# A change to a kernel

A Trainium2 kernel in Tile. Each change is traced through the code before it is run; then its result is given, and at the end why.

## The inputs

From the reference program:

~~~python
kernel_name = 'mk_cond_resid_d2_seqx_r2_fb6e60'
~~~

The reference program's inputs, by name, type and shape:

~~~text
x: float32 [8, 512, 512]
cond_1024: float32 [8, 512]
L0_cond_Wx: float32 [512, 2048]
L0_cond_Wh: float32 [512, 2048]
L0_cond_b: float32 [2048]
L1_cond_conv_b: float32 [512]
L1_cond_Wp: float32 [512, 128]
L1_cond_bp: float32 [128]
L1_cond_Ws: float32 [512, 64]
L1_cond_bs: float32 [64]
L1_cond_A_log: float32 [64]
L1_cond_dt_log: float32 [64]
L1_cond_Wo: float32 [64, 512]
L1_cond_bo: float32 [512]
~~~

## The kernel

This version passes the check below. Lines that stand in the diff are not repeated here, as marked.

~~~python
from contextlib import ExitStack
import concourse.bass as bass
import concourse.tile as tile
from concourse import mybir
# ... lines 5 to 10 stand in the diff
ALU = mybir.AluOpType
AX = mybir.AxisListType
PSUM = bass.MemoryType.PSUM
# ... lines 14 to 34 stand in the diff
        self.free = {i: -10 for i in range(len(banks))}
    def add(self, eng, fn, deps=(), after=-1, gap=1, take=None, give=None, cost=1):
        k = self.n
        self.n += 1
        self.q[eng].append((k, fn, tuple(d for d in deps if d is not None), after, gap, take, give, cost))
        return k
    def _try(self, eng, step, room=1e9):
        q = self.q[eng]
        if not q:
            return 0
        k, fn, deps, after, gap, take, give, cost = q[0]
        if step is not None and step <= after or cost > room:
            return 0
        for d in deps:
            if d not in self.done or (step is not None and self.done[d] + gap > step):
                return 0
        if take is not None:
            ok = [i for i, f in self.free.items() if step is None or f < step]
            if not ok:
                return 0
            i = min(ok, key=lambda i: self.free[i])
            take["i"], take["b"] = i, self.banks[i]
            del self.free[i]
        q.pop(0)
        fn()
        self.done[k] = -10 if step is None else step
        if give is not None:
            self.free[give["i"]] = self.done[k]
# ... lines 63 to 69 stand in the diff
        while any([more(e) and self._try(e, None) for e in engs]):
            pass
@with_exitstack
def lstm_conv_ssm_kernel(ctx: ExitStack, tc: tile.TileContext, xT, condT, wx, wh, brow, cbp, wpp, bpp,
                         wsp, bsp, alogp, dtlogp, wop, bop, outT):
    nc = tc.nc
    T = xT.shape[2]
    NBLK = T // BLK
    l1blocks = [(i * BLK, BLK, PK) for i in range(NBLK - 2)]
    l1blocks += [(T - 64, 32, PK), (T - 32, 16, 4), (T - 16, 8, 4), (T - 8, 8, 2)]
    v, s, pe, sp = nc.vector, nc.scalar, nc.tensor, nc.sync
    cp = ctx.enter_context(tc.tile_pool(name="cp", bufs=1))
# ... lines 82 to 89 stand in the diff
            n *= d
        a = wraw[0:parts, slot, off:off + n]
        if len(shape) == 2:
            a = a.rearrange("p (a b) -> p a b", a=shape[0])
        elif len(shape) == 3:
            a = a.rearrange("p (a b c) -> p a b c", a=shape[0], b=shape[1])
        return a
    ms = tc.manual_schedule()
    ms.__enter__()
    def const(src, name, q=sp):
        t = cp.tile(list(src.shape), F32, name=name)
        q.dma_start(t, src)
        return t
    def load_x(n, t0=0, t1=BLK):
        if n < NBLK:
            sp.dma_start(xbuf[n % 4][:, :, t0 * NB:t1 * NB],
                         xT[:, :, n * BLK + t0:n * BLK + t1, :].rearrange("p k t b -> p k (t b)"))
# ... lines 107 to 159 stand in the diff
    for t in x2b:
        pool.memset(t, 0.0)
    hln2 = cp.tile([128, 1], F32, name="hln2")
    v.memset(hln2, LN2 / 2)
    half = cp.tile([128, 1], F32, name="half")
    v.memset(half, 0.5)
    def softplus_act(a, e, x):
        s.activation(e, a, AF.Exp, scale=-1.0)
        s.activation(a, a, AF.Tanh, scale=0.5, bias=hln2[0:64])
        s.activation(x, a, AF.Square, scale=-0.5, bias=half[0:64])
    def softplus_dve(a, e, x, r, p):
        return [lambda: v.tensor_scalar(p, x, SC4[4], SC4[3], op0=ALU.mult, op1=ALU.add),
                lambda: v.scalar_tensor_tensor(e, a, 1.0, e, op0=ALU.add, op1=ALU.mult),
                lambda: v.tensor_tensor(p, p, x, op=ALU.mult),
                lambda: v.scalar_tensor_tensor(p, p, SC4[2], x, op0=ALU.add, op1=ALU.mult),
                lambda: v.scalar_tensor_tensor(p, p, SC4[1], x, op0=ALU.add, op1=ALU.mult),
                lambda: v.scalar_tensor_tensor(p, p, SC4[0], e, op0=ALU.add, op1=ALU.mult),
                lambda: v.tensor_tensor(r, r, p, op=ALU.add)]
    dect = {}
    for L in sorted(set(L for _, L, _ in l1blocks)):
        dect[L] = cp.tile([64, NB, L], F32, name=f"dect{L}")
        v.memset(dect[L], 0.0)
    carry = cp.tile([64, NB], F32, name="carry")
    v.memset(carry, 0.0)
    sp2 = [cp.tile([64, 2], F32, name=f"sp2{i}") for i in range(5)]
    s.activation(sp2[0], al2, AF.Abs)
    softplus_act(*sp2[0:3])
    dt = sp2[3][:, 1:2]
    dec = cp.tile([64, 1], F32, name="dec")
    decay = [lambda: v.tensor_scalar(sp2[3], al2, 0.0, None, op0=ALU.max), *softplus_dve(*sp2),
             lambda: v.tensor_tensor(dec, sp2[3][:, 0:1], dt, op=ALU.mult),
             lambda: v.tensor_scalar(dec, dec, -1.0, 1.0, op0=ALU.mult, op1=ALU.add)]
# ... lines 192 to 263 stand in the diff
    v.tensor_reduce(m1, cond.rearrange("p k b -> p (k b)"), AX.X, ALU.max, apply_absolute_value=True)
    pe.transpose(fps[0][0:1, 0:128], m1, ident)
    eb = cp.tile([1, 1], F32, name="eb")
    ones = cp.tile([1, 128], F32, name="ones")
    v.memset(ones, 1.0)
# ... lines 269 to 377 stand in the diff
        N = L * NB
        A = t0 + L - 1
        X, Xp = x2b[i % 3], x2b[(i + 2) % 3]
        H0 = 7 * NB
        Lp = l1blocks[i - 1][1] if i else 0
        p1 = hist[-1] if i else {}
        p2 = hist[-2] if i > 1 else {}
        me = {}
        hist.append(me)
        u, ab, rl, C, o = lt[i % 2]
        unit, cost = max(N / 128, 1), N / 1000 + 0.14
        kk = 1
        free = hist[-4].get("out") if i > 2 else None
        halo = None
        if i:
            halo = fl.add("al", lambda: s.activation(X[:, :, 0:H0], Xp[:, :, Lp * NB:Lp * NB + H0], AF.Copy),
                          deps=(p1["x2"], free), after=A)
        x2 = []
        for k in range(0, 4, kk):
            def f(k=k):
                v.scalar_tensor_tensor(X[:, k:k + kk, H0:H0 + N],
                                       hb[n % 2][:, k:k + kk, r0:r0 + L, :].rearrange("p k t b -> p k (t b)"), 0.5,
                                       xbuf[n % 4][:, k:k + kk, r0 * NB:r0 * NB + N], op0=ALU.mult, op1=ALU.add)
            x2 += [fl.add("dve", f, deps=(free,), after=A, cost=kk * cost)] * kk
        me["x2"] = x2[-1]
        cvd = {}
        for j in range(8):
            for k in range(pk, 4):
                def f(k=k, j=j):
                    src = X[:, k, j * NB:j * NB + N]
                    if j:
                        v.scalar_tensor_tensor(cv[:, k, 0:N], src, cond[:, k, j:j + 1], cv[:, k, 0:N],
                                               op0=ALU.mult, op1=ALU.add)
                    elif pk:
                        s.activation(cv[:, k, 0:N], src, AF.Copy, scale=cond[:, k, 0:1])
                    else:
                        s.activation(cv[:, k, 0:N], src, AF.Identity, bias=cb[:, k:k + 1], scale=cond[:, k, 0:1])
                deps = (halo, x2[k], p1.get("proj")) if j == 0 else (cvd[k],) if j == 1 else ()
                cvd[k] = fl.add("dve" if j else "al", f, after=A, deps=deps, cost=cost)
        bk = {}
        for k in range(4):
            def f(k=k, bk=bk):
                pe.matmul(bk["b"][0:64, 0:N], ws[:, k], X[:, k, H0:H0 + N], start=k == 0, stop=k == 3)
            last = fl.add("pl", f, deps=(x2[k], p2.get("u")), after=A, take=bk if k == 0 else None, cost=unit)
# ... lines 422 to 428 stand in the diff
                pe.matmul(bk["b"][:, 0:N], w_, r_, start=m == 0, stop=m == len(mms) - 1)
            last = fl.add("pl", f, deps=deps, after=A, take=None if m else bk, cost=unit)
        me["proj"] = last
        b = bpc if pk else bp
        def act1(bk=bk):
            s.activation(ab[:, 0:N], bk["b"][0:64, 0:N], AF.Abs, bias=b[0:64])
            s.activation(rl[:, 0:N], bk["b"][0:64, 0:N], AF.Relu, bias=b[0:64])
        def act2(bk=bk):
            softplus_act(ab[:, 0:N], e[:, 0:N], x[:, 0:N])
            s.activation(C[:, 0:N], bk["b"][64:128, 0:N], AF.Tanh, bias=b[64:128])
        last = fl.add("al2", act1, deps=(last, p2.get("wo")), gap=0)
        last = fl.add("al2", act2, deps=(last, p1.get("y")), give=bk)
        for f in softplus_dve(ab[:, 0:N], e[:, 0:N], x[:, 0:N], rl[:, 0:N], w[:, 0:N]):
            fl.add("d2", f, deps=(last,), cost=cost)
        def tb(a):
            return a[:, 0:N].rearrange("p (t b) -> p t b", b=NB)
        def bt(a):
            return a[:, 0:N].rearrange("p (b t) -> p t b", b=NB)
        me["u"] = fl.add("d2", lambda: v.scalar_tensor_tensor(bt(e), tb(rl), dt, tb(u), op0=ALU.mult, op1=ALU.mult),
                         cost=cost)
        fl.add("d2", lambda: v.scalar_tensor_tensor(bt(e)[:, 0], carry, dec, bt(e)[:, 0],
                                                    op0=ALU.mult, op1=ALU.add), cost=0.18)
        fl.add("d2", lambda: v.tensor_tensor_scan(w[:, 0:N], dect[L].rearrange("p b t -> p (b t)"), e[:, 0:N], 0.0,
                                                  op0=ALU.mult, op1=ALU.add), cost=1.6 * cost)
        fl.add("d2", lambda: v.tensor_copy(carry, bt(w)[:, L - 1]), cost=0.1)
        me["y"] = y = fl.add("d2", lambda: v.tensor_tensor(tb(C), tb(C), bt(w), op=ALU.mult), cost=1.3 * cost)
        kb = min(2 * NT // N, 4)
        for k0 in range(0, 4, kb):
            bk = {}
            for k in range(k0, k0 + kb):
                def f(k=k, bk=bk):
                    pe.matmul(bk["b"][:, k % kb * N:k % kb * N + N], wo[:, k], C[:, 0:N], start=True, stop=True)
                me["wo"] = last = fl.add("pl2", f, deps=(y,), take=None if k % kb else bk, cost=unit)
            for k in range(k0, k0 + kb):
                def g(k=k, bk=bk):
                    v.scalar_tensor_tensor(o[:, k, 0:N], bk["b"][:, k % kb * N:k % kb * N + N], bo[:, k:k + 1],
                                           X[:, k, H0:H0 + N], op0=ALU.add, op1=ALU.add)
# ... lines 466 to 482 stand in the diff
            self.u = st.tile([128, 2, 16], F32, tag=f"u{h}", name=f"u{t}_{h}")
            self.tc = st.tile([128, 16], F32, tag=f"tc{h}", name=f"tc{t}_{h}", bufs=4)
        def T(self):
            v.transpose(self.Z.rearrange("p g r -> p (g r)"), self.P)
        def t(self):
            v.transpose(self.Zo.rearrange("p g r -> p (g r)"), self.Po)
        def a(self):
            o = self.o
            v.tensor_tensor(self.zp[:, 0:48].rearrange("p (g b) -> p g b", b=8),
                            self.Z[:, :, o:o + 8], self.Z[:, :, o + 8:o + 16], op=ALU.add)
        def b(self):
            o = self.o
            pool.tensor_tensor(self.zo.rearrange("p (g b) -> p g b", b=8),
                            self.Zo[:, :, o:o + 8], self.Zo[:, :, o + 8:o + 16], op=ALU.add)
        def g(self):
            s.activation(self.G[:, 0:48], self.zp[:, 0:48], AF.Tanh, scale=self.inv)
# ... lines 499 to 506 stand in the diff
            s.activation(self.tc, self.zp[:, 48:64], AF.Tanh, scale=0.5)
        def p(self):
            s.activation(self.Gn[:, 64:80], self.zp[:, 48:64], AF.Copy)
        def i(self):
            v.scalar_tensor_tensor(self.S[:, :, 0:8], r8(self.G[:, 48:64]), 1.0, r8(self.tc), op0=ALU.add, op1=ALU.mult)
        def m(self):
            v.scalar_tensor_tensor(self.hf, r8(self.G[:, 48:64]), 1.0, r8(self.tc), op0=ALU.add, op1=ALU.mult)
        def l(self):
# ... lines 515 to 521 stand in the diff
    for t in range(T):
        n, r = divmod(t, BLK)
# ... lines 524 to 531 stand in the diff
        if t:
            h_mm(t, PE_ORDER[0])
        ch = {"A": Chain(t, 0), "B": Chain(t, 1)}
        for op in ORDER.split():
            if op == "H":
                if t:
                    h_mm(t, PE_ORDER[1])
# ... lines 539 to 554 stand in the diff
                    got = fl.pop("xd", t, left) or fl.pop("d2", t, left) or fl.pop("dve", t, left)
                    left -= got
                    if not got:
                        break
# ... lines 559 to 574 stand in the diff
        nl1 += 1
    fl.drain(("al2", "d2", "d2", "d2", "pl", "pl", "dve", "al"))
    fl.drain()
    assert not any(fl.q.values())
    ms.__exit__(None, None, None)
def layout(x, cond, Wx, Wh, b, cb, Wp, bp, Ws, bs, Al, dl, Wo, bo):
    import numpy as np
# ... lines 582 to 589 stand in the diff
    gb = b.reshape(4, 4, 4, 32)
    wx = np.stack([gx[:, :, g, :, k, :] for g, k in zip(order, chunk)], 3).reshape(128, 4, 4, 512)
    wh = np.stack([gh[:, :, g, :, k, :] for g, k in zip(order, chunk)], 3).reshape(128, 4, 4, 512)
    bb = np.zeros((2, 32, 16, 32), np.float32)
    for n, (g, k) in enumerate(zip(order, chunk)):
        bb[:, 4 * (g != 3):4 * (g != 3) + 4, n] = gb[g, :, k, :]
    bb = bb.reshape(64, 512)
    xT = rows(x.transpose(2, 1, 0).reshape(512, T * 8)).reshape(128, 4, T, 8)
    cT = rows(cond.T)
    wo = Wo.reshape(64, 4, 4, 32).transpose(0, 2, 1, 3).reshape(64, 4, 128)
    c1 = lambda a: np.ascontiguousarray(a.reshape(-1, 1))
    d = dict(xT=xT, condT=cT, wx=wx, wh=wh, brow=bb, cb=rows(cb)[:, :, 0], wp=rows(Wp), bp=c1(bp),
             ws=rows(Ws), bs=c1(bs), alog=c1(Al), dtlog=c1(dl), wo=wo, bo=rows(bo)[:, :, 0])
    return {k: np.ascontiguousarray(a) for k, a in d.items()}
def unlayout(o, T):
    import numpy as np
    return np.ascontiguousarray(o.reshape(4, 32, 4, T, 8).transpose(4, 3, 0, 2, 1).reshape(8, T, 512))
def kernel(x, cond_1024, L0_cond_Wx, L0_cond_Wh, L0_cond_b, L1_cond_conv_b, L1_cond_Wp, L1_cond_bp,
           L1_cond_Ws, L1_cond_bs, L1_cond_A_log, L1_cond_dt_log, L1_cond_Wo, L1_cond_bo):
    import numpy as _np
    import concourse.bacc as _bacc
    import concourse.tile as _tile
    from concourse import mybir as _mybir
    from concourse.bass_utils import run_bass_kernel_spmd as _run
    ins = layout(*(_np.asarray(a) for a in (
        x, cond_1024, L0_cond_Wx, L0_cond_Wh, L0_cond_b, L1_cond_conv_b, L1_cond_Wp, L1_cond_bp,
        L1_cond_Ws, L1_cond_bs, L1_cond_A_log, L1_cond_dt_log, L1_cond_Wo, L1_cond_bo)))
    T = x.shape[1]
    nc = _bacc.Bacc("TRN2", target_bir_lowering=False, num_devices=1)
    arrays, args = {}, []
    for name, a in ins.items():
        arrays[f"in_{name}_dram"] = a
        args.append(nc.dram_tensor(f"in_{name}_dram", a.shape, _mybir.dt.from_np(a.dtype), kind="ExternalInput").ap())
    args.append(nc.dram_tensor("out_0_dram", (128, 4, T, 8), F32, kind="ExternalOutput").ap())
    with _tile.TileContext(nc) as tc:
        lstm_conv_ssm_kernel(tc, *args)
    r = _run(nc, [arrays], core_ids=[0])
    return unlayout(r.results[0]["out_0_dram"], T)
~~~

## The check

Each version is built for the chip and then run in the instruction-level simulator with its race detector on. The run must end, and the outputs must be finite and agree with the reference within bounds. A version can fail by a data race, a semaphore race, a deadlock, NaN or inf, wrong values, a read of memory that it has not written, or a refusal by the build. The simulator fills memory that was never written with NaN and refuses most reads of bytes that still belong to an earlier tile. Tile gives a tile its slot at its first write; tiles of one tag take their slots in the order in which the code first writes them, while other ready work may be reordered; a deadlock over slots is found when the kernel is built.

## Change 1, to the kernel above

~~~diff
--- before.py
+++ after.py
@@ -5,6 +5,7 @@
 from concourse.masks import make_identity
 from concourse._compat import with_exitstack
 F16 = mybir.dt.float16
+BF16 = mybir.dt.bfloat16
 F32 = mybir.dt.float32
 I32 = mybir.dt.int32
 AF = mybir.ActivationFunctionType
@@ -14,21 +15,21 @@
 NB = 8
 BLK = 32
 NT = BLK * NB
+XB = 16
 EXP1 = float(1 << 23)
-FMAX = 65504.0
-ORDER = "TA aA gA TB H tA bA aB vA tB X cA gB bB oA vB cB kA iA mA pA oB lA kB iB pB mB lB f q E"
-PE_ORDER = ("A0h A0l A1h A1l B0h A2h A2l A3h A3l B0l B1h B1l B2h B2l B3h B3l",
-            "a0h a0l a1h a1l a2h a2l a3h a3l b0h b0l b1h b1l b2h b2l b3h b3l")
-COLS = {"A": (0, 192), "b": (192, 256), "B": (256, 448), "a": (448, 512)}
+ORDER = "TA tA H aA gA bA TB X vA oA aB gB cA tB kA pA bB oB vB iA mA cB lA kB pB iB mB lB f q R E"
+PE_ORDER = ("A0 A1 B0h A2 A3 B0l B1 B2 B3", "b0 b1 b2 b3")
+COLS = {"A": (64, 320), "B": (320, 512), "b": (0, 64)}
 DUMMY = 4
+ROOM = 6
 FILL = 0.8
-PK = 2
+PK = 1
 TAILD = 14
 LN2 = 0.6931471805599453
 SC4 = (0.50000000196943715, 0.16666578983769903, 0.10006213430882915, 0.06990354708447671, 0.07043664317052891)
 class Filler:
     def __init__(self, banks):
-        self.q = {q: [] for q in ("po", "xa", "xd", "pl2", "d2", "al2", "pl", "dve", "al", "sp")}
+        self.q = {q: [] for q in ("xp", "xa", "xd", "pl2", "d2", "al2", "pl", "dve", "al", "sp")}
         self.done = {}
         self.n = 0
         self.banks = banks
@@ -63,7 +64,7 @@
         return cost
     def pop(self, eng, step, room=1e9):
         return self._try(eng, step, room)
-    def drain(self, engs=("po", "xa", "xd", "al2", "d2", "d2", "d2", "pl2", "pl2", "pl", "pl", "dve", "al", "sp"),
+    def drain(self, engs=("xp", "xa", "xd", "al2", "d2", "d2", "d2", "pl2", "pl2", "pl", "pl", "dve", "al", "sp"),
               upto=None):
         def more(e):
             return self.q[e] and (upto is None or self.q[e][0][0] <= upto)
@@ -82,8 +83,9 @@
     st = ctx.enter_context(tc.tile_pool(name="st", bufs=2))
     pp = ctx.enter_context(tc.tile_pool(name="pp", bufs=1, space=PSUM))
     xbuf = [cp.tile([128, 4, NT], F32, name=f"x{i}") for i in range(4)]
-    wb = [[cp.tile([128, 4, 4, 512], F16, name=f"w{m}{p}") for p in "hl"] for m in "hx"]
-    wraw = cp.tile([128, 8, 2048], F32, name="wraw")
+    wb = [cp.tile([128, 4, 4, 512], F16, name=f"wh{p}") for p in "hl"]
+    wraw = cp.tile([128, 4, 2048], F32, name="wraw")
+    wxr = cp.tile([128, 4, 2048], F32, name="wxr")
     def carve(slot, off, shape, parts=128):
         n = 1
         for d in shape:
@@ -107,53 +109,54 @@
     seen = cp.tile([128, 1], F32, name="seen")
     v.memset(seen, 0.0)
     s.activation(seen, seen, AF.Tanh)
-    seq = [(0, 0), (1, 0), (1, 1), (1, 2), (1, 3), (0, 1), (0, 2), (0, 3)]
+    seenv, seenp = cp.tile([128, 1], F32, name="seenv"), cp.tile([128, 1], F32, name="seenp")
+    seq = [(1, 0), (0, 0), (1, 1), (1, 2), (1, 3), (0, 1), (0, 2), (0, 3)]
     for c, (m, k) in enumerate(seq):
-        sp.dma_start(wraw[:, c], (wh, wx)[m][:, k].rearrange("p q c -> p (q c)"))
+        for a in ((0, 1024), (1024, 2048)) if c == 7 else ((0, 2048),):
+            sp.dma_start((wraw, wxr)[m][:, k, slice(*a)], (wh, wx)[m][:, k].rearrange("p q c -> p (q c)")[:, slice(*a)])
         if c == 0:
+            load_x(0, 0, 16)
             cond = const(condT, "cond")
             braw = const(brow, "braw", s)
             al2 = cp.tile([64, 2], F32, name="al2")
             s.dma_start(al2[:, 0:1], alogp)
             s.dma_start(al2[:, 1:2], dtlogp)
-        if c == 1:
-            load_x(0, 0, 16)
     load_x(0, 16, BLK)
     load_x(1)
     cb, wp, bp = const(cbp, "cb"), const(wpp, "wp"), const(bpp, "bp")
     ws, bs, wo, bo = const(wsp, "ws"), const(bsp, "bs"), const(wop, "wo"), const(bop, "bo")
     hb = [cp.tile([128, 4, BLK, NB], F32, name=f"hb{i}") for i in range(2)]
     stat = [cp.tile([128, 4, 32], F16, name=f"stat{i}") for i in range(2)]
-    xs = [cp.tile([128, 4, BLK // 2, 32], F16, name=f"xs{i}") for i in range(2)]
-    xc = cp.tile([128, 4, NT], F32, name="xc")
+    xw = [cp.tile([128, 2, 4, 512], F16, name=f"xw{i}") for i in range(3)]
+    sel = [cp.tile([128, XB // 2, 32], BF16, name=f"sel{i}") for i in range(3)]
+    pick = cp.tile([128, XB // 2, 32], F32, name="pick")
+    rs = [cp.tile([128, 2], F32, name=f"rs{i}") for i in range(3)]
+    xabs = cp.tile([128, 4, XB * NB], F32, name="xabs")
+    wpj = cp.tile([128, NB, 4, 128], F32, name="wpj")
     gate = [[cp.tile([128, 128], F32, name=f"gate{h}{i}") for i in range(4)] for h in range(2)]
     x2b = [cp.tile([128, 4, 7 * NB + NT], F32, name=f"x2b{i}") for i in range(3)]
     hpb = [[pp.tile([128, 512], F32, name=f"hp{h}{i}") for i in range(2)] for h in range(2)]
-    hpo = pp.tile([128, 512], F32, name="hpo")
+    def sums(c, P):
+        a, b = COLS[c]
+        return hpb[1][P % 2][:, 0:192] if c == "B" else hpb[0][P % 2][:, a:b]
     zp = [pp.tile([128, 64], F32, name=f"zp{i}") for i in range(2)]
-    fps = [pp.tile([128, 2 * NT], F32, name="fps0")]
-    def sums(c, P):
-        if c == "a":
-            return hpo[:, 0:64]
-        return hpb[c == "B"][P % 2][:, slice(192, 256) if c == "b" else slice(0, 192)]
+    fps = [pp.tile([128, 2 * NT], F32, name=f"fps{i}") for i in range(2)]
     pool = nc.gpsimd
     ident = cp.tile([128, 128], F32, name="ident")
     make_identity(nc, ident)
     bmov = cp.tile([128, 512], F16, name="bmov")
     pool.memset(bmov, 0.0)
-    bst = [cp.tile([128, 4, 32], F16, name=f"bst{i}") for i in range(2)]
-    id4 = lambda r: ident[:, r:r + 4].unsqueeze(2).to_broadcast([128, 4, 8])
-    b8 = cp.tile([128, 4, 8], F32, name="b8")
-    for i in range(2):
-        pool.memset(bst[i], 0.0)
+    bst = cp.tile([128, 4, 128], F16, name="bst")
+    b8 = cp.tile([128, 4], F32, name="b8")
     for i in range(2):
         pool.memset(stat[i], 0.0)
-    v.tensor_scalar(b8, id4(0), 2048.0, None, op0=ALU.mult)
-    for r, f in ((4, 1024.0), (32, 1.0), (36, 0.5)):
-        v.scalar_tensor_tensor(b8, id4(r), f, b8, op0=ALU.mult, op1=ALU.add)
-    for i in range(2):
-        v.tensor_copy(bst[i][:, :, 16:24], b8)
-    v.tensor_copy(bst[1][:, :, 0:8], b8)
+    pool.memset(pick, 0.0)
+    pool.tensor_copy(pick.rearrange("p m (j r) -> p m j r", j=2)[:, :, :, 0:8],
+                     ident.rearrange("p (m j b) -> p m j b", j=2, b=NB))
+    v.tensor_scalar(b8, ident[:, 0:4], 4096.0, None, op0=ALU.mult)
+    for r, f in ((4, 2048.0), (32, 2.0), (36, 1.0)):
+        v.scalar_tensor_tensor(b8, ident[:, r:r + 4], f, b8, op0=ALU.mult, op1=ALU.add)
+    v.tensor_copy(bst, b8.unsqueeze(2).to_broadcast([128, 4, 128]))
     for h in range(2):
         for i in range(4):
             pool.memset(gate[h][i], 0.0)
@@ -192,72 +195,78 @@
     for d in dect.values():
         decay.append(lambda d=d: v.tensor_scalar(d[:, :, 1:], d[:, :, 1:], dec, None, op0=ALU.add))
     sq = cp.tile([128, 4], F32, name="sq")
-    SW = cp.tile([128, 4, 2], F32, name="sw")
-    SX = cp.tile([128, 4], F32, name="sx")
-    CL = cp.tile([128, 2, 4], F32, name="cl")
+    nrm = cp.tile([128, 4], F32, name="nrm")
     junk = cp.tile([128, 2048], F16, name="junk")
-    wpart = lambda w, g: w.rearrange("p (a c) -> p a c", c=256)[:, :, 64 * (g == 0):64 + 192 * (g == 0)]
+    wpart = lambda w, g: w.rearrange("p (a c) -> p a c", c=256)[:, :, 192 * g:192 + 64 * g]
     CLS = (0, 1)
-    def norm(c):
-        k = seq[c][1]
-        s.activation(junk, wraw[:, c], AF.Square, accum_out=sq[:, k:k + 1])
-    def scales(c):
-        k = seq[c][1]
-        i = slice(k, k + 1)
-        bits = sq.bitcast(I32)[:, i]
-        return [lambda: v.tensor_single_scalar(bits, bits, 0x7F000000, op=ALU.bitwise_and),
-                lambda: v.tensor_scalar(SW.bitcast(I32)[:, k, 0:1], bits, -0.5, 196 * EXP1, op0=ALU.mult, op1=ALU.add),
-                lambda: v.tensor_scalar(SW.bitcast(I32)[:, k, 1:2], bits, -0.5, 195 * EXP1, op0=ALU.mult, op1=ALU.add),
-                lambda: v.tensor_scalar(SX.bitcast(I32)[:, i], bits, 0.5, 58 * EXP1, op0=ALU.mult, op1=ALU.add)]
-    def scale(c, g):
-        m, k = seq[c]
-        return SW[:, k, 1 - g:2 - g] if m else 0.25 * (1 + g)
-    def part(c, g, p, a):
-        m, k = seq[c]
-        return wpart(wb[m][p][:, k].rearrange("p q c -> p (q c)"), g)[:, a]
-    def hi(eng, c, g, a=slice(0, 8)):
-        args = part(c, g, 0, a), wpart(wraw[:, c], g)[:, a]
+    def norm(k):
+        s.activation(junk, wxr[:, k], AF.Square, accum_out=sq[:, k:k + 1])
+    def double_g(k):
+        g = wpart(wxr[:, k], 1)
+        pool.tensor_scalar(g, g, 2.0, None, op0=ALU.mult)
+    def hi(eng, k, g, a=slice(0, 8)):
+        args = wpart(wb[0][:, k].rearrange("p q c -> p (q c)"), g)[:, a], wpart(wraw[:, k], g)[:, a]
         if eng is s:
-            s.activation(*args, AF.Copy, scale=scale(c, g))
+            s.activation(*args, AF.Copy, scale=0.5 * (1 + g))
         else:
-            eng.tensor_scalar(*args, scale(c, g), None, op0=ALU.mult)
-    def lo(c, g, a=slice(0, 8)):
-        v.scalar_tensor_tensor(part(c, g, 1, a), wpart(wraw[:, c], g)[:, a], scale(c, g), part(c, g, 0, a),
+            eng.tensor_scalar(*args, 0.5 * (1 + g), None, op0=ALU.mult)
+    def lo(k, g, a=slice(0, 8)):
+        v.scalar_tensor_tensor(wpart(wb[1][:, k].rearrange("p q c -> p (q c)"), g)[:, a], wpart(wraw[:, k], g)[:, a],
+                               0.5 * (1 + g), wpart(wb[0][:, k].rearrange("p q c -> p (q c)"), g)[:, a],
                                op0=ALU.mult, op1=ALU.subtract)
-    def x_parts(n, k, t0=0, t1=BLK):
-        pr = lambda a: a[:, k, t0 * NB:t1 * NB].rearrange("p (m j b) -> p m j b", j=2, b=NB)
-        st_ = xs[n % 2][:, k, t0 // 2:t1 // 2].rearrange("p m (j r) -> p m j r", j=2)
-        return pr(xbuf[n % 4]), pr(xc), (st_[:, :, :, 0:8], st_[:, :, :, 8:16])
     def warm(n, w):
         for _ in range(n):
-            pe.matmul(hpb[1][1][:, 0:256], ident, w, start=True, stop=True)
-    XG = ("Ab", "B", "a")
-    def group(P, g):
-        if g == "Ab":
-            return hpb[0][P % 2][:, 0:256], slice(0, 256)
-        return sums(g, P), slice(*COLS[g])
-    def bias_mm(P, g):
-        d, c = group(P, g)
-        for q in range(4):
-            pe.matmul(d[32 * q:32 * q + 32, :], bst[P > 0][:, q], bmov[:, c],
-                      start=True, stop=False, tile_position=(0, 32 * q), skip_group_check=True)
-    def x_mm(P, g, ks):
-        S = xs[P // (BLK // 2) % 2]
-        d, c = group(P, g)
-        for k in ks:
-            for W in wb[1]:
-                for q in range(4):
-                    pe.matmul(d[32 * q:32 * q + 32, :], S[:, k, P % (BLK // 2)], W[:, k, q, c],
-                              start=False, stop=False, tile_position=(0, 32 * q), skip_group_check=True)
-    def h_mm(t, seq):
+            pe.matmul(hpb[0][0][:, 0:128], ident, w, start=True, stop=True)
+    def x_mm(P, g):
+        m, p = divmod(P, XB // 2)
+        d, c = (hpb[0][P % 2][:, 0:320], slice(0, 320)) if g == 0 else (sums("B", P), slice(*COLS["B"]))
+        for part in range(2):
+            for q in range(4):
+                pe.matmul(d[32 * q:32 * q + 32, :], sel[m % 3][:, p], xw[m % 3][:, part, q, c],
+                          start=part == 0 and P > 0, stop=False, tile_position=(0, 32 * q), skip_group_check=True)
+    def h_mm(t, seq, first=()):
         S = stat[t % 2]
         o = 16 * (t % 2)
-        for c, k, p in seq.split():
-            d = sums(c, t // 2)
-            for q in range(4):
-                pe.matmul(d[32 * q:32 * q + o + 16, :], S[:, int(k), 0:o + 16],
-                          wb[0]["hl".index(p)][:, int(k), q, slice(*COLS[c])],
-                          start=False, stop=k + p == "3l", tile_position=(0, 32 * q), skip_group_check=True)
+        n = o + 16 if t else 32
+        for w in seq.split():
+            d = sums(w[0], t // 2)
+            k = int(w[1])
+            for p in range(2) if len(w) == 2 else ("hl".index(w[2]),):
+                for q in range(4):
+                    pe.matmul(d[32 * q:32 * q + n, :], S[:, k, 0:n],
+                              wb[p][:, k, q, slice(*COLS[w[0]])],
+                              start=w in first and p == 0, stop=k == 3 and p == 1,
+                              tile_position=(0, 32 * q), skip_group_check=True)
+    def x_bound(m, d):
+        for k in range(4):
+            pe.matmul(d, xabs[:, k], nrm[:, k:k + 1], start=k == 0, stop=False)
+        pe.matmul(d, ones64, bmax, start=False, stop=True)
+    def x_scales(m, d):
+        r = rs[m % 3]
+        bits = r.bitcast(I32)
+        f = [lambda: v.tensor_scalar(r[:, 0:1], d, 16384.0, None, op0=ALU.max),
+             lambda: v.tensor_single_scalar(bits[:, 0:1], bits[:, 0:1], 0x7F800000, op=ALU.bitwise_and),
+             lambda: v.tensor_scalar(bits[:, 1:2], bits[:, 0:1], -1.0, 268 * EXP1, op0=ALU.mult, op1=ALU.add),
+             lambda: v.tensor_scalar(bits[:, 0:1], bits[:, 0:1], 1.0, -14 * EXP1, op0=ALU.mult, op1=ALU.add)]
+        if m == 0:
+            f.append(lambda: v.tensor_tensor(r[0:8, 0:1], r[0:8, 0:1], SC[0:8], op=ALU.mult))
+        return f
+    def x_sel(m):
+        s.activation(sel[m % 3], pick, AF.Copy, scale=rs[m % 3][:, 0:1])
+    def x_abs(m):
+        n, c = divmod(m, BLK // XB)
+        s.activation(xabs, xbuf[n % 4][:, :, c * 128:c * 128 + 128], AF.Abs)
+    def x_prod(m, q, k, d, a=slice(0, 512)):
+        n, c = divmod(m, BLK // XB)
+        pe.matmul(d[:, a], xbuf[n % 4][:, k, c * 128:c * 128 + 128], wxr[:, k, 512 * q + a.start:512 * q + a.stop],
+                  start=False, stop=k == 3, skip_group_check=True)
+    def x_bias(q, d):
+        pe.matmul(d, bst[:, q], bmov, start=True, stop=False, skip_group_check=True)
+    def x_hi(m, q, d):
+        s.activation(xw[m % 3][:, 0, q], d, AF.Copy, scale=rs[m % 3][:, 1:2])
+    def x_lo(m, q, d):
+        v.scalar_tensor_tensor(xw[m % 3][:, 1, q], d, rs[m % 3][:, 1:2], xw[m % 3][:, 0, q],
+                               op0=ALU.mult, op1=ALU.subtract)
     v.tensor_scalar(bmov[0:64], braw, 1.0 / 2048, None, op0=ALU.mult)
     v.scalar_tensor_tensor(bmov[32:64], bmov[32:64], -2048.0, braw[32:64], op0=ALU.mult, op1=ALU.add)
     m1 = cp.tile([128, 1], F32, name="m1")
@@ -269,109 +278,105 @@
     SCI = cp.tile([128, 2], F32, name="sci")
     SC, INV0 = SCI[:, 0:1], SCI[:, 1:2]
     S0 = stat[0]
-    c2 = xc[:, :, 248:256]
-    XQ = 12 * NB
+    c2 = cp.tile([128, 4, 8], F32, name="c2")
+    bmax, ones64 = cp.tile([64, 1], F32, name="bmax"), cp.tile([64, 128], F32, name="ones64")
+    v.memset(ones64, 2.0)
+    v.tensor_reduce(bmax, braw, AX.X, ALU.max, apply_absolute_value=True)
     first = [lambda: v.tensor_reduce(eb, fps[0][0:1, 0:128], AX.X, ALU.max),
              lambda: v.tensor_scalar(eb, eb, 8192.0, None, op0=ALU.max),
              lambda: v.tensor_single_scalar(eb.bitcast(I32), eb.bitcast(I32), 0x7F800000, op=ALU.bitwise_and),
              lambda: pe.matmul(fps[0][:, 256:257], ones, eb, start=True, stop=True),
              lambda: v.tensor_scalar(SC.bitcast(I32), fps[0].bitcast(I32)[:, 256:257], -1.0, 267 * EXP1,
                                      op0=ALU.mult, op1=ALU.add),
-             lambda: v.tensor_scalar(INV0.bitcast(I32), fps[0].bitcast(I32)[:, 256:257], 1.0, -13 * EXP1,
+             lambda: v.tensor_scalar(INV0.bitcast(I32), fps[0].bitcast(I32)[:, 256:257], 1.0, -14 * EXP1,
                                      op0=ALU.mult, op1=ALU.add),
              lambda: v.tensor_scalar(c2, cond, SC, 2.0, op0=ALU.mult, op1=ALU.mult),
              lambda: v.tensor_copy(S0[:, :, 0:8], c2),
-             lambda: v.tensor_tensor(S0[:, :, 8:16], c2, S0[:, :, 0:8], op=ALU.subtract),
-             lambda: v.tensor_scalar(bst[0][:, :, 0:8], b8, SC, None, op0=ALU.mult)]
-    xq = [lambda: v.tensor_tensor(xc[:, :, 0:XQ], xbuf[0][:, :, 0:XQ], SX.unsqueeze(2).to_broadcast([128, 4, XQ]),
-                                  op=ALU.mult),
-          lambda: v.tensor_scalar(xc[:, :, 0:8], xc[:, :, 0:8], SC, None, op0=ALU.mult),
-          lambda: v.tensor_scalar(xc[:, :, 0:XQ], xc[:, :, 0:XQ], FMAX, -FMAX, op0=ALU.min, op1=ALU.max)]
-    for k in range(4):
-        _, tmp, dst = x_parts(0, k, 0, 12)
-        xq.append(lambda tmp=tmp, dst=dst: s.activation(dst[0], tmp, AF.Copy))
-    for k in range(4):
-        _, tmp, dst = x_parts(0, k, 0, 12)
-        xq.append(lambda tmp=tmp, dst=dst: v.tensor_tensor(dst[1], tmp, dst[0], op=ALU.subtract))
+             lambda: v.tensor_tensor(S0[:, :, 8:16], c2, S0[:, :, 0:8], op=ALU.subtract)]
     def run(*fs):
         for f in fs:
             f()
-    def both(f, eng, c):
+    def both(f, *a):
         for g in CLS:
-            f(*((eng, c, g) if eng else (c, g)))
-    run(*first[:4])
-    for c in range(8):
-        warm(DUMMY, wraw[:, c, 0:256])
-    run(*first[4:])
+            f(*a, g)
+    run(*first)
+    warm(DUMMY, ident)
+    x_abs(0)
+    xb0 = [fps[0], fps[1], hpb[0][1], hpb[1][1]]
+    double_g(0)
+    for q in range(4):
+        x_bias(q, xb0[q])
+    for q in range(4):
+        x_prod(0, q, 0, xb0[q])
+    norm(0)
     both(hi, s, 0)
-    norm(1)
-    both(lo, None, 0)
-    norm(2)
-    run(*scales(1))
-    both(hi, v, 1)
-    both(lo, None, 1)
-    run(*scales(2))
-    both(hi, v, 2)
-    norm(3)
-    both(lo, None, 2)
-    run(*scales(3))
-    both(hi, s, 3)
-    norm(4)
-    both(lo, None, 3)
-    run(*scales(4))
-    both(hi, s, 4)
-    both(hi, s, 5)
-    run(*xq[:3])
-    both(lo, None, 4)
-    both(lo, None, 5)
-    run(*xq[3:7])
-    both(hi, s, 6)
-    run(*xq[7:])
-    both(lo, None, 6)
-    hi(s, 7, 0, slice(0, 4))
-    hi(v, 7, 0, slice(4, 8))
-    hi(s, 7, 1)
-    lo(7, 0, slice(4, 8))
-    lo(7, 0, slice(0, 4))
-    lo(7, 1)
-    for j in range(2):
-        v.tensor_scalar(CL[:, j], SW[:, :, 0], FMAX * (1 - 2 * j), None, op0=ALU.mult)
-    for g in XG:
-        bias_mm(0, g)
-    for m, k in seq:
-        if m:
-            for g in XG:
-                x_mm(0, g, (k,))
-        else:
-            h_mm(0, " ".join(f"{c}{k}{p}" for c in "ABab" for p in "hl"))
+    both(lo, 0)
+    h_mm(0, "A0 b0 B0", ("A0", "B0"))
+    for k in range(1, 4):
+        double_g(k)
+        for q in range(4):
+            x_prod(0, q, k, xb0[q])
+        norm(k)
+    sqi = sq.bitcast(I32)
+    v.tensor_single_scalar(sqi, sqi, 0x7F000000, op=ALU.bitwise_and)
+    v.tensor_scalar(nrm.bitcast(I32), sqi, 0.5, 65 * EXP1, op0=ALU.mult, op1=ALU.add)
+    bnd = zp[0][:, 0:1]
+    x_bound(0, bnd)
+    run(*x_scales(0, bnd))
+    both(hi, s, 1)
+    x_sel(0)
+    for q in range(4):
+        x_hi(0, q, xb0[q])
+        x_lo(0, q, xb0[q])
+    both(lo, 1)
+    h_mm(0, "A1 b1 B1")
+    for g in range(2):
+        x_mm(0, g)
+    both(hi, s, 2)
+    both(lo, 2)
+    h_mm(0, "A2 b2 B2")
+    for a in (slice(0, 4), slice(4, 8)):
+        hi(s, 3, 0, a)
+        hi(s, 3, 1, a)
+        lo(3, 0, a)
+        lo(3, 1, a)
+    h_mm(0, "A3 b3 B3")
     cv = carve(0, 0, (4, NT))
     e, w, x = (carve(0, 1024 + 256 * i, (NT,), 64) for i in range(3))
     lt = [[carve(1, 1024 * i + 256 * j, (NT,), 64) for j in range(4)] + [carve(2, 1024 * i, (4, NT))] for i in range(2)]
     fl = Filler(fps)
     for f in decay:
         fl.add("dve", f, cost=0.2)
-    wpj = wraw[:, 3:5].rearrange("p s c -> p (s c)").rearrange("p (j k c) -> p j k c", j=8, k=4)
     bpc = cp.tile([128, 1], F32, name="bpc")
     bk0 = {}
     for k in range(4):
         last = fl.add("pl", lambda k=k: pe.matmul(bk0["b"][:, 0:1], wp[:, k], cb[:, k:k + 1], start=k == 0, stop=k == 3),
                       take=bk0 if k == 0 else None)
     fl.add("al", lambda: s.activation(bpc, bk0["b"][:, 0:1], AF.Identity, bias=bp), deps=(last,), gap=0, give=bk0)
+    wpjd = {}
     for k in range(4):
         for j in range(8):
-            fl.add("al", lambda k=k, j=j: s.activation(wpj[:, j, k], wp[:, k], AF.Copy, scale=cond[:, k, j:j + 1]))
+            wpjd[k] = fl.add("al", lambda k=k, j=j: s.activation(wpj[:, j, k], wp[:, k], AF.Copy, scale=cond[:, k, j:j + 1]))
     xlast = {}
-    def add_x(n, t0=0, after=-1):
-        for k in range(4):
-            src, tmp, dst = x_parts(n, k, t0)
-            sx = SX[:, k:k + 1]
-            a = fl.add("po", lambda k=k, src=src, tmp=tmp: nc.gpsimd.tensor_scalar(
-                tmp, src, CL[:, 0, k:k + 1], CL[:, 1, k:k + 1], op0=ALU.min, op1=ALU.max),
-                deps=(xlast.get((n - 1, k)),), after=after)
-            a = fl.add("xa", lambda sx=sx, tmp=tmp, dst=dst: s.activation(dst[0], tmp, AF.Copy, scale=sx),
-                       deps=(a,), after=after)
-            xlast[n, k] = fl.add("xd", lambda sx=sx, tmp=tmp, dst=dst: v.scalar_tensor_tensor(
-                dst[1], tmp, sx, dst[0], op0=ALU.mult, op1=ALU.subtract), deps=(a,), after=after, cost=0.4)
+    def add_x(m, after):
+        a = fl.add("xa", lambda: x_abs(m), after=after)
+        bk = {}
+        a = fl.add("xp", lambda bk=bk: x_bound(m, bk["b"][:, 0:1]), deps=(a,), take=bk, cost=1)
+        fs = x_scales(m, None)
+        for i, f in enumerate(fs):
+            if i == 0:
+                r = rs[m % 3]
+                f = lambda bk=bk, r=r: v.tensor_scalar(r[:, 0:1], bk["b"][:, 0:1], 16384.0, None, op0=ALU.max)
+            a = fl.add("xd", f, deps=(a,) if i == 0 else (), cost=0.1, give=bk if i == 0 else None)
+        fl.add("xa", lambda: x_sel(m), deps=(a,))
+        for q in range(4):
+            bk = {}
+            fl.add("xp", lambda q=q, bk=bk: x_bias(q, bk["b"]), take=bk, cost=0.5)
+            for k in range(4):
+                for c in range(2):
+                    b = fl.add("xp", lambda q=q, bk=bk, k=k, c=c: x_prod(m, q, k, bk["b"], slice(256 * c, 256 * c + 256)), cost=2)
+            b = fl.add("xa", lambda q=q, bk=bk: x_hi(m, q, bk["b"]), deps=(b,))
+            xlast[m] = fl.add("xd", lambda q=q, bk=bk: x_lo(m, q, bk["b"]), deps=(b,), give=bk, cost=0.65)
     hist = []
     def add_l1(i, t0, L, pk):
         n, r0 = divmod(t0, BLK)
@@ -422,7 +427,7 @@
         fl.add("al", lambda bk=bk: s.activation(u[:, 0:N], bk["b"][0:64, 0:N], AF.Identity, bias=bs),
                deps=(last,), gap=0, give=bk)
         bk = {}
-        mms = [(wpj[:, j, k], X[:, k, j * NB:j * NB + N], (halo, x2[k])) for k in range(pk) for j in range(8)]
+        mms = [(wpj[:, j, k], X[:, k, j * NB:j * NB + N], (halo, x2[k], wpjd[k])) for k in range(pk) for j in range(8)]
         mms += [(wp[:, k], cv[:, k, 0:N], (cvd[k],)) for k in range(pk, 4)]
         for m, (w_, r_, deps) in enumerate(mms):
             def f(m=m, w_=w_, r_=r_, bk=bk):
@@ -466,17 +471,18 @@
                 me["out"] = fl.add("d2", g, deps=(last,), gap=0, give=bk if k == k0 + kb - 1 else None, cost=cost)
         fl.add("sp", lambda: sp.dma_start(outT[:, :, t0:t0 + L, :].rearrange("p k t b -> p k (t b)"), o[:, :, 0:N]),
                deps=(me["out"],))
-    add_x(0, 12)
+    add_x(1, -1)
     class Chain:
         def __init__(self, t, half):
             h = half
             self.o = 16 * (t % 2)
             self.S = stat[(t + 1) % 2][:, 2 * h:2 * h + 2, 16 - self.o:32 - self.o]
             self.G, self.Gn = gate[h][t % 4], gate[h][(t + 1) % 4]
-            self.P, self.Po = sums("AB"[h], t // 2), sums("ab"[h], t // 2)
+            P = sums("AB"[h], t // 2)
+            self.P, self.Po = P[:, 0:192], sums("b", t // 2) if h else P[:, 192:256]
             self.zp = zp[h]
             self.hf = hb[(t // BLK) % 2][:, 2 * h:2 * h + 2, t % BLK, :]
-            self.inv = 1.0 if t else INV0
+            self.inv = 0.5 if t else INV0
             self.Z = st.tile([128, 6, 32], F32, tag=f"Z{h}", name=f"Z{t}_{h}")
             self.Zo = st.tile([128, 2, 32], F32, tag=f"Zo{h}", name=f"Zo{t}_{h}", bufs=4)
             self.zo = st.tile([128, 16], F32, tag=f"zo{h}", name=f"zo{t}_{h}", bufs=4)
@@ -499,8 +505,9 @@
         def o_(self):
             s.activation(self.G[:, 48:64], self.zo, AF.Tanh, scale=self.inv)
         def v(self):
-            v.scalar_tensor_tensor(self.u, self.G[:, 16:48].rearrange("p (a s) -> p a s", a=2), 1.0,
-                                   self.G.rearrange("p (a s) -> p a s", a=2)[:, :, 0:16], op0=ALU.add, op1=ALU.mult)
+            v.scalar_tensor_tensor(self.u, self.G[:, 0:32].rearrange("p (a s) -> p a s", a=2), 1.0,
+                                   self.G[:, 32:96].rearrange("p (a s) -> p a s", a=2)[:, :, 0:16],
+                                   op0=ALU.add, op1=ALU.mult)
         def c(self):
             v.scalar_tensor_tensor(self.zp[:, 48:64], self.u[:, 1], 0.5, self.u[:, 0], op0=ALU.mult, op1=ALU.add)
         def k(self):
@@ -515,7 +522,7 @@
             v.tensor_tensor(self.S[:, :, 8:16], self.hf, self.S[:, :, 0:8], op=ALU.subtract)
     def dummy(n):
         for _ in range(n):
-            pe.matmul(hpb[1][0][:, 0:256], wb[0][1][:, 0, 0, 0:128], wb[0][0][:, 0, 0, 0:256], start=True, stop=True)
+            pe.matmul(hpb[0][0][:, 0:256], wb[1][:, 0, 0, 0:128], wb[0][:, 0, 0, 0:256], start=True, stop=True)
     def r8(a):
         return a.rearrange("p (k b) -> p k b", b=8)
     nl1 = 0
@@ -524,8 +531,8 @@
         if r == 0:
             assert all(h["x2"] in fl.done for h, (b0, *_) in zip(hist, l1blocks) if b0 < t - BLK)
             load_x(n + 2)
-            if n + 1 < NBLK:
-                add_x(n + 1, 0, t)
+        if t % XB == 0 and t // XB + 2 < T // XB:
+            add_x(t // XB + 2, t - 1)
         if nl1 < len(l1blocks) and l1blocks[nl1][0] + l1blocks[nl1][1] <= t:
             add_l1(nl1, *l1blocks[nl1])
             nl1 += 1
@@ -539,16 +546,15 @@
             elif op == "X":
                 P = t // 2 + 1
                 if 2 * P < T:
-                    assert P < 6 or all(xlast[2 * P // BLK, k] in fl.done for k in range(4))
-                    for g in XG[1:] if t % 2 else XG[:1]:
-                        bias_mm(P, g)
-                        x_mm(P, g, range(4))
-                room = (1 if t < T - 32 else 3) if 2 * P < T else 4
-                while room > 0:
-                    cost = fl.pop("pl2", t) or fl.pop("pl", t)
-                    room -= cost
-                    if not cost:
-                        break
+                    assert P < XB // 2 or xlast[P // (XB // 2)] in fl.done, (t, P)
+                    x_mm(P, t % 2)
+                room = ROOM if t < T - 32 else ROOM + 1 if 2 * P < T else 8
+                for w_ in ("xp", "xp", "pl2", "xp", "pl", "pl2", "pl", "pl", "pl", "pl"):
+                    while room > 0:
+                        cost = fl.pop(w_, t)
+                        room -= cost
+                        if not cost or cost >= 1:
+                            break
             elif op == "f":
                 left = FILL
                 while True:
@@ -559,16 +565,16 @@
             elif op == "q":
                 if t % 2:
                     s.activation(seen, ch["B"].tc[:, 0:1], AF.Copy)
+            elif op == "R":
+                if t % 2:
+                    v.tensor_copy(seenv, ch["B"].zo[:, 0:1])
+                    pool.tensor_copy(seenp, ch["B"].G[:, 48:49])
             elif op == "E":
                 for _ in range(2):
                     fl.pop("xa", t) or fl.pop("al2", t) or fl.pop("al", t)
-                fl.pop("po", t)
             else:
                 getattr(ch[op[1]], "o_" if op[0] == "o" else op[0])()
         fl.pop("sp", t)
-    for b in (hpb[0][0], hpb[0][1], hpb[1][1]):
-        fl.free[len(fl.banks)] = -10
-        fl.banks.append(b)
     dummy(TAILD)
     while nl1 < len(l1blocks):
         add_l1(nl1, *l1blocks[nl1])
@@ -582,8 +588,8 @@
     def rows(w):
         w = w.reshape(4, 4, 32, -1)
         return np.ascontiguousarray(w.transpose(0, 2, 1, 3).reshape(128, 4, -1))
-    order = [3, 3, 0, 0, 1, 1, 2, 2] * 2
-    chunk = [0, 1] * 3 + [2, 3] * 4 + [0, 1]
+    order = [2, 2, 0, 0, 1, 1, 3, 3] * 2
+    chunk = [2, 3] + [0, 1] * 4 + [2, 3] * 3
     T = x.shape[1]
     gx = rows(Wx).reshape(128, 4, 4, 4, 4, 32)
     gh = rows(Wh).reshape(128, 4, 4, 4, 4, 32)
~~~

### Trace

1. The hunks, in order.
- `BF16`, `XB = 16`, `ROOM = 6`, `PK = 1`; new `ORDER`, `PE_ORDER`, `COLS`; queue "po" becomes "xp".
- `wb` holds only Wh; `wraw` shrinks to 4 slots; new `wxr`.
- Loads: Wx into `wxr`, Wh into `wraw`, last load split.
- New SBUF tiles `xw`, `sel`, `pick`, `rs`, `xabs`, `wpj`, `seenv`, `seenp`; `hpo` goes, `fps` becomes two banks; `bst` is [128,4,128].
- New `double_g`, `x_bound`, `x_scales`, `x_sel`, `x_abs`, `x_prod`, `x_bias`, `x_hi`, `x_lo`; `x_mm` and `h_mm` get new start flags.
- `c2`, `bmax`, `ones64`; prologue rewritten.
- `add_x` rewritten; `wpjd` deps added.
- `Chain`: new `P`, `Po`, `inv = 0.5`, `v`.
- Loop: new X and R; extra filler banks removed; `dummy` on `hpb[0][0]`.
- `layout`: new `order`, `chunk`.

2. PSUM banks: `hpb` 4, `zp` 2, `fps` 2, total 8, as before (4+1+2+1).

3. SBUF bytes per partition, the large tiles: `xbuf` 16384, `wb` 32768, `wraw` 32768, `wxr` 32768, `xw` 3×8192=24576, `wpj` 16384, `x2b` 14976, `hb` 8192, `junk` 4096, `gate` 4096, `braw`, `wp`, `wo`, `xabs` 2048 each, `sel` 1536, `pick`, `bst`, `bmov`, `ws`, `dect[32]` about 1024 each. This gives about 201,900. The small tiles and `st` add about 7 KiB, so about 204 KiB.
The old version had `wb` 65536, `wraw` 65536, `xs` 8192 and `xc` 4096, together 143,360. The new replacements (`wb`, `wraw`, `wxr`, `xw`, `wpj`, `xabs`, `sel`, `pick`, `bst` growth, `ones64`) total 32768×3+24576+16384+2048+1536+1024+512+512 = 144,896. Growth is about 1.5 KiB plus a few padded scalars. The Trainium skill, "SBUF — State Buffer", gives about 208 KiB usable. The exact total needs unprinted tiles; the estimate fits.

4. Gate layout. Column group n covers 32 columns. n=0,1 are gate 2 of chunks 2,3 ("b", 0:64). n=2..7 are gates 0,1,3 of chunks 0,1, and n=8,9 are gate 2 of chunks 0,1 ("A", 64:320). n=10..15 are gates 0,1,3 of chunks 2,3 ("B"). So `P[:, 0:192]` is i,f,g and `P[:, 192:256]` of A is o. `wpart(w, 1)` takes columns 192:256 of every 256, that is n=6,7,14,15, all gate 3, which matches the doubling.
In `v`, `G[0:32]` is (i,f) and `G[32:96]` with a=2 gives columns 32:48 (g) and 64:80 (c, written by `p` into `Gn[:, 64:80]`). So u0=(i+1)g and u1=(f+1)c, which agrees with `c`.

5. Scales. The state is 2h. `hi` scales Wh by 0.5 (1 for g), which gives hW (2hW for g). `bst` holds 4096/2048/2/1 against `bmov` = b/2048 and its negated residual. Rows 0:4 (g) get factor 2 and rows 4:8 get factor 1. The residual rows follow the same scheme, with coefficients doubled. `inv = 0.5` gives z/2, and z for g.
At t=0, `c2 = 2·SC·cond`, with SC = 2^13/eb and `INV0` = eb/2^14, so SC·INV0 = 0.5. `r[0:8,0:1]` is multiplied by SC only for m=0, and rows 0:8 are t=0. In `x_scales` the exponents 268 and −14 give r1 = 2^14/B and r0 = B/2^14, whose product is 1. Values stay at or below 2^15 in f16. `sel` is a power of two, exact in bf16.

6. `pick` viewed as m=8, j=2, r=16: 8·2·16 = 256, and `ident` is 8·2·8 = 128 columns. Partition 16m+8j+b is token 2m+j, batch b of a 16-step block, and lands in output row 16j+b. This matches `o = 16*(t%2)`.

7. Written-bits at P=0. `warm` and `pe.transpose` come earlier. `h_mm(0, "A0 b0 B0", ("A0","B0"))` uses n=32. `A0` p=0 starts on `hpb[0][0][32q:32q+32, 64:320]`. The Trainium skill, "PSUM — Partial Sum Buffer", states that this clears the bits of the whole bank in those quadrants. `b0` at columns 0:64 then finds its bits clear and overwrites the `warm` data. `S0` columns 16:32 are zero from the memset. `x_mm(0, g)` has start false and accumulates. For P>0, `x_mm(P,0)` starts over 0:320 and `x_mm(P,1)` over B, both before `h_mm(2P)`: X at t=2P−2 and t=2P−1.

8. Is `xb0` reused too early? `hpb[0][1]` and `hpb[1][1]` are read by `x_hi` and `x_lo` before `x_mm(1, ·)` is traced at t=0 and t=1. `fps[0]` is read by the `first` chain before `x_bias`. `bnd = zp[0][:,0:1]` is read before chain A writes `zp`. In `x_prod` the two column halves accumulate onto the `x_bias` start, which covers all 512 columns.

9. Bank sharing in the loop. TA, tA and tB all read `hpb[0][P%2]` on VectorE. In `ORDER`, "H" (`b0..b3`, TensorE writes to columns 0:64) follows TA and tA, and tB follows H. Tile serialises same-bank pairs of two engines within a tensor, and each `hpb` entry is one tensor. X writes the other parity. `x_hi` (ScalarE) and `x_lo` (VectorE) on one bank are ordered through `xw[:,0,q]`.

10. `double_g(k)` rewrites `wxr` in place on GpSimd after the DMA, and `x_prod` and `norm` are traced after it. `wraw` slots 0..2 are carved after the last `lo`, and slot 3 is no longer aliased because `wpj` has its own tile. `wpjd` makes the projection wait for `wpj`, which matters since "al" may lag.

11. Rotation. `add_x(m)` is issued at t=16(m−2). Slot m%3 was last read by `x_mm` for block m−3, at t ≤ 16(m−2)−3, so the order holds. For m=2 at t=0, `xbuf[1]` is already loaded. For m=4 at t=32, n=2 was loaded at t=0. `xabs` is overwritten by `x_abs(m+1)`, which sits in "xa" behind `x_hi(m,3)`, and that follows `x_bound(m)`. In "xp", `x_bias` for q=0 can precede the scales, but `x_hi` sits behind `x_sel`, which depends on them.

12. Can the filler jam or miss the assert? Banks are taken in queue order and given back by ops that do not need a new bank. One block costs 1+4·(0.5+16) = 67 units of "xp". Three "xp" turns per step at cost 2 use the room of 6, so a block takes about 12 steps plus bank handoffs.
Blocks 1 and 2 are both queued by t=0. Block 1 is needed at t=14 (P=8): 32 products at 3 per step take 11 steps, plus the bound, plus a final `x_hi` and `x_lo`. With two banks, `bk0` is also taken briefly by "pl". By hand: t=0 `x_abs` in E, t=1 bound, bias and products begin, ending near t=12; `x_hi` at t=13 in E; `x_lo` at t=14 in f, after X.
That estimate needs correcting. At t=0 the "xp" bound is blocked, so "pl" takes one bank, returned in E at t=0 or t=1. At t=1 the bound leaves room 5, then bias and one product, then another, so 2 products if a bank is free. That leaves 30 products over t=2..11, with biases trimming some steps, so the end is near t=12. `x_hi` depends with gap 1 (t=13) and `x_lo` falls at t=14. The margin is about zero. Lines 559–574, which may hold a prologue drain, are left out, and the loop's `room > 0` test lets a product run at room 0.5, so biases cost no product. The products then end at t=11, `x_hi` runs at t=12 and `x_lo` at t=13, one step before the assert. This holds if a bank is free at each bias.

13. Operand legality. `x_mm` multiplies a bf16 stationary `sel` by an f16 moving `xw`; the Trainium skill does not say whether mixed 2-byte types are refused. GpSimd ops touch only SBUF (`wxr`, `pick`, `G`, `seenp`). `x_lo` has one PSUM tensor input. `seenv` and `seenp` are only written.

14. Weighing. No certain fault follows from the printed lines. The riskiest access is the shared bank `hpb[0][P%2]` holding groups A and b. It is closed by `start=w in first and p == 0` on `A0` and by `start=part == 0 and P > 0` over columns 0:320. The remaining risks are a build refusal (the mixed-type matmul, the thin assert margin at t=14, SBUF space) and a race around the "R" ops and the `st` slots. The forecast is a pass.

Verdict before the run: it passes the check (chance of passing: 62 in 100).

### Result

The version passed the check. It also gave the right result on a Trainium2 chip.

## Why change 1 passed

A near version read memory that it had not written, or went out of bounds:

~~~text
RuntimeError: Attempt to read data for psum tensor hp00_139 (id: 1) accessed memory that's partially uninitialized
~~~

From that version to this one:

~~~diff
--- before.py
+++ after.py
@@ -228,4 +228,5 @@
         S = stat[t % 2]
         o = 16 * (t % 2)
+        n = o + 16 if t else 32
         for w in seq.split():
             d = sums(w[0], t // 2)
@@ -233,5 +234,5 @@
             for p in range(2) if len(w) == 2 else ("hl".index(w[2]),):
                 for q in range(4):
-                    pe.matmul(d[32 * q:32 * q + o + 16, :], S[:, k, 0:o + 16],
+                    pe.matmul(d[32 * q:32 * q + n, :], S[:, k, 0:n],
                               wb[p][:, k, q, slice(*COLS[w[0]])],
                               start=w in first and p == 0, stop=k == 3 and p == 1,
~~~

The weak place is the first step pair, P=0. There `x_mm` runs with `start=part == 0 and P > 0` false and writes all 32 partitions of each quadrant, so the group is opened by `h_mm(0, "A0 b0 B0", ("A0", "B0"))`.

In the near version that call wrote `d[32 * q:32 * q + o + 16, :]` with `o = 0`: 16 rows per quadrant. Rows 32q+16 to 32q+31 of `hpb[0][0]` held only what `warm` wrote, columns 0:128, and columns 128:320 were never written.

The rule is in the Trainium skill, "PSUM — Partial Sum Buffer": a matmul write sets the written-bit per quadrant and column, also on partitions whose data it leaves untouched, so a later matmul without start adds onto stale data. The message names `hp00_139`, which is `hpb[0][0]`, but not the instruction. The reader is likely the accumulation of `x_mm(0, 0)` over columns 0:320. By the same rule a chip would add leftover bytes into the sums of t=1 (not run).

`n = o + 16 if t else 32` closes this. At t=0 the matmuls write all 32 rows, and `S[:, k, 16:32]` is zero from `pool.memset(stat[i], 0.0)`, so those rows start at zero. For P>0, `x_mm` itself starts on all 32 rows.

The trace in hindsight. Step 7 decided it: n=32 at t=0 and zero `S0` columns 16:32. It never tested what 16 rows would leave, and step 14 credits only the start flags, which the two versions share.

Step 5, "its negated residual": false; `bmov[32:64]` is `braw` − 2048·`bmov`, the residual itself.

Step 12, lines "which may hold a prologue drain, are left out": false; they are printed in the diff (ops q, R, E, `dummy(TAILD)`, the closing `while`) and hold no prologue drain. Its final count stands: products end at t=11, `x_hi` at 12, `x_lo` at 13.

Step 3, "about 7 KiB" and "needs unprinted tiles": false; the kernel and the diff together print every tile. The `st` tiles alone take 6,656 bytes per partition, and `ident`, `ones`, `ones64`, `stat`, `dect[16]` and `dect[8]` take 2,816 more, so the total is above 206 KiB and closer to the limit than step 3 says.

The result settles the bf16×f16 matmul, the assert at t=14 and SBUF space: it built and gave right values on the chip. The race detector reported nothing around "R".

To carry over. When a change moves the start flag of a PSUM accumulation to another matmul, compare the partitions and columns that the opening matmuls write with those of every later matmul without start. On trn2, rows left out inside a written quadrant get their bit set and accumulate onto stale data.
